# A change to a kernel

A Trainium2 kernel in Tile for eight cores. Each change is traced through the code before it is run; then its result is given, and at the end why.

## The inputs

From the reference program:

~~~python
kernel_name = 'mk_decoder_preln_d1_seqx_r4_8e9115'
~~~

The reference program's inputs, by name, type and shape, before any split over the cores:

~~~text
x: bfloat16 [2, 1024, 256]
ctx_1024: bfloat16 [2, 77, 256]
L0_attn_Wc_down: bfloat16 [256, 128]
L0_attn_Wq_up: bfloat16 [128, 256]
L0_attn_Wkv_up: bfloat16 [128, 32]
L0_attn_Wc_proj: bfloat16 [256, 256]
L0_xattn_W_qkv: bfloat16 [256, 768]
L0_xattn_b_qkv: bfloat16 [768]
L0_xattn_W_out: bfloat16 [256, 256]
L0_xattn_b_out: bfloat16 [256]
L0_ffn_gate_w: bfloat16 [14, 256]
L0_ffn_w1: bfloat16 [14, 256, 512]
L0_ffn_b1: bfloat16 [14, 512]
L0_ffn_w2: bfloat16 [14, 512, 256]
L0_ffn_b2: bfloat16 [14, 256]
~~~

## The kernel

This version passes the check below. Parts that the changes do not touch are left out, as marked.

~~~python
import numpy as np
# ... lines 2 to 13 stand in the diff
def kernel(tc, ins, outs):
    nc = tc.nc
    bf = ml_dtypes.bfloat16
    p = np.arange(128)
    mk = np.stack([np.where(p[:, None] <= 4 * np.arange(32)[None, :] + i, BIG, 0.0) for i in range(4)])
# ... lines 19 to 27 left out
    ):
        def c(shape, dt, name):
            return cst.tile(shape, dt, name=name)
        def smt():
            return ps.tile([128, 1024], F32, name="S", tag="S")
        def misc():
# ... lines 34 to 40 stand in the diff
            wcd = c([128, 2, 128], BF, "wcd")
            wqu = c([128, 256], BF, "wqu")
            wkvu = c([128, 32], BF, "wkvu")
            ident = c([128, 128], BF, "ident")
            gm = c([128, 8, 256], BF, "gm")
            cmask = c([128, 32], BF, "cmask")
            iota = c([128, 14], F32, "iota")
            xo = c([128, 2, 256], BF, "xo")
# ... lines 49 to 53 left out
            nc.sync.dma_start(out=xo[:], in_=xor_[bass.ds(i4, 1)].rearrange("o p t d -> p (o t) d"))
            nc.scalar.dma_start(out=xt[:, 0:4], in_=xr[:, 0:4])
            nc.scalar.dma_start(out=wqu[:], in_=ins["L0_attn_Wq_up"][:, :])
            wkvu_ = nc.sync.dma_start(out=wkvu[:], in_=ins["L0_attn_Wkv_up"][:, :])
            nc.sync.dma_start(out=xt[:, 4:8], in_=xr[:, 4:8])
            nc.sync.dma_start(out=cmask[:], in_=cmask_d[bass.ds(i4, 1)].rearrange("o p r -> p (o r)"))
            nc.scalar.preload_act_table_set("natural_log_exp_and_others")
            nc.gpsimd.memset(ident[:], 1.0)
            nc.gpsimd.affine_select(ident[:], ident[:], pattern=[[1, 128]], compare_op=OP.is_equal, fill=0.0,
                                    base=0, channel_multiplier=-1)
            gm8 = c([128, 8], F32, "gm8")
            nc.gpsimd.memset(gm8[:], 0.25)
            nc.gpsimd.affine_select(gm8[:], gm8[:], pattern=[[-16, 8]], compare_op=OP.is_ge, fill=0.0,
                                    base=0, channel_multiplier=1)
            nc.gpsimd.affine_select(gm8[:], gm8[:], pattern=[[16, 8]], compare_op=OP.is_ge, fill=0.0,
                                    base=15, channel_multiplier=-1)
            eps = c([128, 1], F32, "eps")
            nc.vector.memset(eps[:], 1e-5)
            ones = c([128, 256], BF, "ones")
            nc.vector.memset(ones[:], 1.0)
            zer = c([128, 272], BF, "zer")
            nc.vector.memset(zer[:], 0.0)
            for g in range(8):
                nc.vector.tensor_scalar(gm[:, g, :], ones[:], gm8[:, g:g + 1], None, op0=OP.mult)
            V = c([128, 8, 17], BF, "V")
            nc.gpsimd.memset(V[:, :, 16:17], 1.0)
            brow = c([128, 128], BF, "brow")
            nc.gpsimd.memset(brow[:], 0.0)
# ... lines 82 to 98 stand in the diff
            nc.sync.dma_start(out=brow[0:56, :], in_=ins["L0_ffn_b1"].rearrange("e (c p) -> (e c) p", p=128))
            nc.sync.dma_start(out=brow[56:60, :], in_=bq[0:512].rearrange("(c p) -> c p", p=128))
            nc.sync.dma_start(out=gw[0:14, :], in_=ins["L0_ffn_gate_w"][:, :])
            nc.sync.dma_start(out=wqkv[:], in_=ins["L0_xattn_W_qkv"].rearrange("(k p) d -> p k d", p=128))
            wcp = c([128, 2, 256], BF, "wcp")
# ... lines 104 to 110 left out
            nc.sync.dma_start(out=b2[0:14, :], in_=ins["L0_ffn_b2"][:, :])
            w1 = c([128, 14, 2, 512], BF, "w1")
            w2 = c([128, 14, 4, 256], BF, "w2")
            for e in range(0, 14, 2):
                nc.sync.dma_start(
                    out=w1[:, e:e + 2], in_=ins["L0_ffn_w1"][e:e + 2].rearrange("e (k p) f -> p e k f", p=128))
                nc.sync.dma_start(
                    out=w2[:, e:e + 2], in_=ins["L0_ffn_w2"][e:e + 2].rearrange("e (k p) d -> p e k d", p=128))
            def evac(eng, dst, src):
                if eng is nc.scalar:
# ... lines 121 to 232 stand in the diff
                pend = []
                nc.tensor.matmul(O[t][:, 0:272], zer[:, 0:128], zer[:, 0:272], start=True, stop=False, skip_group_check=True)
                def pv(j, gs):
                    for g in gs:
                        for h in (g, 8 + g):
                            nc.tensor.matmul(O[t][:, h * 17:(h + 1) * 17], PT[t, j][:, h, :], V[:, j, :],
                                             start=False, stop=(j == 4 * t + 3), skip_group_check=True)
                for j in range(4 * t + 4):
                    lo = max(0, 32 * (j - 4 * t))
                    w = 128 - lo
                    st = {128: 256, 96: 256, 64: 128, 32: 64}[w]
                    n = min(8, 1024 // st)
                    for g0 in range(0, 8, n):
# ... lines 246 to 252 stand in the diff
                            strip = PT[t, j][:].rearrange("p (c g) w -> p c g w", c=2)[:, :, g0:g0 + n, lo:lo + 32]
                            nc.vector.tensor_tensor(
                                strip, strip, cmask[:].unsqueeze(1).unsqueeze(1).to_broadcast([128, 2, n, 32]), op=OP.min)
                        for a in pend:
                            pv(*a)
                        pend = [(j, range(g0, g0 + n))]
                        yield
                for a in pend:
                    pv(*a)
# ... lines 262 to 269 stand in the diff
                nc.tensor.transpose(mb[:, 0:128], brow[:], ident[:])
# ... lines 271 to 283 stand in the diff
                for cc in range(2):
                    for k in range(2):
                        nc.tensor.matmul(m[:, cc * 77:(cc + 1) * 77], wqkv[:, k, 256 + cc * 128:256 + (cc + 1) * 128],
                                         ctxT[:, k, :], start=(k == 0), stop=(k == 1))
                for cc in range(2):
                    nc.vector.tensor_scalar(k2T[:, cc, :], m[:, cc * 77:(cc + 1) * 77], bT[:, 58 + cc:59 + cc], None, op0=OP.add)
                for cc in range(2):
                    nc.gpsimd.tensor_tensor(k2z[:, cc], k2T[:, cc, :].unsqueeze(1).to_broadcast([128, 8, 77]),
                                            gm[:, :, 0:77], op=OP.mult)
                yield
                m = misc()
                for k in range(2):
                    nc.tensor.matmul(m[0:77, 0:256], ctxT[:, k, :], wqkv[:, k, 512:768], start=(k == 0), stop=(k == 1))
# ... lines 297 to 335 stand in the diff
                for cc in range(2):
                    for k in range(2):
                        nc.tensor.matmul(m[:, cc * 128:(cc + 1) * 128], wqkv[:, k, cc * 128:(cc + 1) * 128], xT2[:, k, :],
                                         start=(k == 0), stop=(k == 1))
                for cc in range(2):
                    nc.vector.tensor_scalar(q2[:, cc, :], m[:, cc * 128:(cc + 1) * 128], bT[:, 56 + cc:57 + cc], None,
                                            op0=OP.add)
                yield
                P2 = w_([128, 16, 128], BF, "P2")
                for cc in range(2):
                    S = smt()
                    for g in range(8):
                        nc.tensor.matmul(S[0:77, g * 128:(g + 1) * 128], k2z[:, cc, g, :], q2[:, cc, :], start=True, stop=True)
                    nc.scalar.activation(P2[0:77, cc * 8:(cc + 1) * 8, :], S[0:77, :].rearrange("p (g w) -> p g w", g=8), AF.Exp)
                    yield
# ... lines 351 to 420 stand in the diff
                for _ in g:
                    k += 1
# ... lines 423 to 462 stand in the diff
            cc.remote_dma_broadcast_einops(every[:], mine[:].rearrange("p t d -> p (t d)"), remote_sem=recv, repeat="R p f -> S p R f")
            cc.wait_inc(recv, 16, acquire=[every[:]])
        ev = every[:].rearrange("p (b i) (t d) -> p b i t d", b=2, t=2)
        for b in range(2):
            for t in range(2):
                dst = out[b, t * 512:(t + 1) * 512, :].rearrange("(p i) d -> p i d", i=4)
                nc.sync.dma_start(out=dst, in_=ev[:, b, :, t, :])
~~~

## The check

Each version is built for the chip and then run in the instruction-level simulator with its race detector on. The run must end, and the outputs must be finite and agree with the reference within bounds. A version can fail by a data race, a semaphore race, a deadlock, NaN or inf, wrong values, a read of memory that it has not written, or a refusal by the build. The simulator fills memory that was never written with NaN and refuses most reads of bytes that still belong to an earlier tile. Tile gives a tile its slot at its first write; tiles of one tag take their slots in the order in which the code first writes them, while other ready work may be reordered; a deadlock over slots is found when the kernel is built.

## Change 1, to the kernel above

~~~diff
--- before.py
+++ after.py
@@ -2,12 +2,16 @@
 import ml_dtypes
 import concourse.bass as bass
 from concourse import mybir
+from concourse.dve_ops import TENSOR_ADD_SAT
 BF = mybir.dt.bfloat16
 F32 = mybir.dt.float32
 U16 = mybir.dt.uint16
 AF = mybir.ActivationFunctionType
 OP = mybir.AluOpType
 AX = mybir.AxisListType
+I32 = mybir.dt.int32
+F16 = mybir.dt.float16
+ET = mybir.EngineType
 BIG = 3.0e38
 def input_shard_spec():
     return {"x": ("core_a", None, None), "ctx_1024": ("core_a", None, None)}
@@ -34,7 +38,6 @@
             return ps.tile([128, 512], F32, name="M", tag="M")
         def w_(shape, dt, name):
             return wk.tile(shape, dt, name=name, tag=name)
-        ET = mybir.EngineType
         with tc.manual_schedule():
             xt = c([128, 8, 256], BF, "xt")
             xr = x[0].rearrange("(j p) d -> p j d", p=128)
@@ -82,17 +85,34 @@
             gw = c([128, 256], BF, "gw")
             nc.gpsimd.memset(gw[:], 0.0)
             PT = {}
-            for t in range(2):
-                for j in range(4 * t + 4):
-                    PT[t, j] = c([128, 16, 128], BF, f"PT{t}_{j}")
+            for j in range(4):
+                PT[0, j] = PT[1, 4 + j] = c([128, 16, 128], BF, f"PTd{j}")
+            PT[1, 0] = PT[1, 2] = c([128, 16, 128], BF, "PTa")
+            PT[1, 1] = PT[1, 3] = c([128, 16, 128], BF, "PTb")
             for jj in range(1, 4):
                 nc.gpsimd.memset(PT[0, jj][:, :, 0:32 * jj], 0.0)
             b2 = c([128, 256], BF, "b2")
             nc.gpsimd.memset(b2[:], 0.0)
             nc.gpsimd.iota(iota[:], pattern=[[1, 14]], base=0, channel_multiplier=0,
                            allow_small_or_imprecise_dtypes=True)
-            for jj in range(1, 4):
-                nc.gpsimd.memset(PT[1, 4 + jj][:, :, 0:32 * jj], 0.0)
+            iota5 = c([128, 512], F16, "iota5")
+            xg = c([128, 2, 768], BF, "xg")
+            yT_ = c([128, 2, 768], BF, "yT_")
+            xe = [c([128, 2, 256], BF, f"xe{i}") for i in range(4)]
+            ye = [c([128, 2, 256], BF, f"ye{i}") for i in range(2)]
+            hT = [c([128, 4, 256], BF, f"hT{i}") for i in range(2)]
+            identf = c([128, 128], F32, "identf")
+            tri = c([128, 128], BF, "tri")
+            V2 = c([128, 16, 17], BF, "V2")
+            nc.gpsimd.memset(V2[:, :, 16:17], 1.0)
+            nc.gpsimd.tensor_copy(identf[:], ident[:])
+            nc.gpsimd.memset(tri[:], 1.0)
+            nc.gpsimd.affine_select(tri[:], tri[:], pattern=[[1, 128]], compare_op=OP.is_gt, fill=0.0,
+                                    base=0, channel_multiplier=-1)
+            nc.gpsimd.iota(iota5[:], pattern=[[1, 512]], base=0, channel_multiplier=0, allow_small_or_imprecise_dtypes=True)
+            nc.gpsimd.memset(xg[:, :, 512:768], 0.0)
+            nc.gpsimd.memset(ye[0][:], 0.0)
+            nc.gpsimd.memset(ye[1][:], 0.0)
             wqkv = c([128, 2, 768], BF, "wqkv")
             ctxs = c([128, 256], BF, "ctxs")
             nc.sync.dma_start(out=ctxs[0:77, :], in_=ctx[0])
@@ -121,112 +141,186 @@
                     eng.copy(dst, src)
                 else:
                     eng.tensor_copy(dst, src)
-            def ln_stats(src):
-                st = w_([128, 6], F32, "st")
-                mv = w_([128, 2], F32, "mv")
-                nc.vector.bn_stats(st[:], src)
-                nc.vector.bn_aggr(mv[:], st[:])
-                l = w_([128, 1], F32, "lnl")
-                r = w_([128, 1], F32, "lnr")
-                nc.scalar.activation(l[:], mv[:, 1:2], AF.Ln, bias=eps[:])
-                nc.scalar.activation(r[:], l[:], AF.Exp, scale=-0.5)
-                return mv, r
-            def layer_norm(src, dst):
-                mv, r = ln_stats(src)
-                nc.vector.tensor_scalar(dst, src, mv[:, 0:1], r[:], op0=OP.subtract, op1=OP.mult)
-            def transp2(src, dst, eng):
-                m = misc()
-                mb = m[:].bitcast(BF).rearrange("p (a b) -> p a b", b=128)
+            def rstd_of(dst, var, tmp):
+                nc.scalar.activation(tmp, var, AF.Ln, bias=eps[:])
+                nc.scalar.activation(dst, tmp, AF.Exp, scale=-0.5)
+            xT = c([128, 2, 1024], BF, "xT")
+            stx = c([128, 10, 6], F32, "stx")
+            mvx = c([128, 10, 2], F32, "mvx")
+            rsx = c([128, 10], F32, "rsx")
+            lnx = c([128, 10], F32, "lnx")
+            Krep = c([128, 8, 8, 16], BF, "Krep")
+            kv_ = c([128, 8, 32], F32, "kv_")
+            KT = [c([128, 2, 128], BF, f"KT{j}") for j in range(4)]
+            qz = [c([128, 8, 2, 128], BF, f"qz{t}") for t in range(2)]
+            wsum = c([128, 1], F32, "wsum")
+            wcT = c([128, 256], BF, "wcT")
+            nmean = c([128, 1], F32, "nmean")
+            wcTc = c([128, 256], BF, "wcTc")
+            wqc = c([128, 2, 256], BF, "wqc")
+            wkv = c([128, 2, 32], BF, "wkv")
+            def kt(j):
+                return KT[j // 2][:, j % 2, :]
+            def bn(i):
+                src = xt[:, i, :] if i < 8 else xo[:, i - 8, :]
+                nc.vector.bn_stats(stx[:, i, :], src)
+            def ag(i):
+                nc.vector.bn_aggr(mvx[:, i, :], stx[:, i, :])
+            def xtr(j0):
+                m = misc()
+                mb = m[:].bitcast(BF)[:, 0:512].rearrange("p (k j b) -> p k j b", k=2, j=2)
+                for jj in range(2):
+                    for k in range(2):
+                        nc.tensor.transpose(mb[:, k, jj, :], xt[:, j0 + jj, k * 128:(k + 1) * 128], ident[:])
+                return mb
+            def xtr_evac(eng, mb, j0):
+                evac(eng, xT[:, :, j0 * 128:(j0 + 2) * 128], mb.rearrange("p k j b -> p k (j b)"))
+            def kvmm(j0, n):
+                m = misc()
+                mk_ = m[:, 0:32 * n].rearrange("p (j d) -> p j d", j=n)
+                for jj in range(n):
+                    j = j0 + jj
+                    for k in range(2):
+                        nc.tensor.matmul(mk_[:, jj, :], xT[:, k, j * 128:(j + 1) * 128], wkv[:, k, :],
+                                         start=(k == 0), stop=(k == 1))
+                return mk_
+            def krep(eng, src, j0, n):
+                for jj in range(n):
+                    j = j0 + jj
+                    eng.tensor_scalar(Krep[:, j], src[:, jj, 0:16].unsqueeze(1).to_broadcast([128, 8, 16]),
+                                      rsx[:, j:j + 1], None, op0=OP.mult)
+                eng.tensor_tensor(V[:, j0:j0 + n, 0:16], src[:, :, 16:32],
+                                  rsx[:, j0:j0 + n].unsqueeze(2).to_broadcast([128, n, 16]), op=OP.mult)
+            def krepT(j0):
+                m = misc()
+                mb = m[:].bitcast(BF)[:, 0:256].rearrange("p (j b) -> p j b", j=2)
+                for jj in range(2):
+                    nc.tensor.transpose(mb[:, jj, :], Krep[:, j0 + jj].rearrange("p g d -> p (g d)"), ident[:])
+                return mb
+            def own_tr(t):
+                m = misc()
+                mb = m[:].bitcast(BF)[:, 0:256].rearrange("p (k b) -> p k b", k=2)
+                for k in range(2):
+                    nc.tensor.transpose(mb[:, k, :], xo[:, t, k * 128:(k + 1) * 128], ident[:])
+                return mb
+            def qmm(xoT):
+                m = misc()
+                for k in range(2):
+                    nc.tensor.matmul(m[:, 0:256], xoT[:, k, :], wqc[:, k, :], start=(k == 0), stop=(k == 1))
+                return m[:, 0:256]
+            def tr2(src):
+                m = misc()
+                mb = m[:].bitcast(BF)[:, 0:256].rearrange("p (k b) -> p k b", k=2)
                 for k in range(2):
                     nc.tensor.transpose(mb[:, k, :], src[:, k * 128:(k + 1) * 128], ident[:])
-                evac(eng, dst, mb[:, 0:2, :])
+                return mb
+            def qzmul(t, qT, eng, g, n=2):
+                eng.tensor_tensor(
+                    qz[t][:, g:g + n].rearrange("p g c r -> p g (c r)"),
+                    qT[:].rearrange("p c r -> p (c r)").unsqueeze(1).to_broadcast([128, n, 256]),
+                    gm[:, g:g + n, :], op=OP.mult)
             m = misc()
             mb = m[:].bitcast(BF)
             for k in range(2):
                 nc.tensor.transpose(mb[:, k * 128:(k + 1) * 128], wcd[:, k, :], ident[:])
-            wsum = c([128, 1], F32, "wsum")
-            wcT = c([128, 256], BF, "wcT")
             nc.scalar.activation(wcT[:], mb[:, 0:256], AF.Copy, accum_out=wsum[:])
-            nmean = c([128, 1], F32, "nmean")
             nc.vector.tensor_scalar(nmean[:], wsum[:], 1.0 / 256, None, op0=OP.mult)
-            wcTc = c([128, 256], BF, "wcTc")
+            bn(0)
             nc.vector.tensor_scalar(wcTc[:], wcT[:], nmean[:], None, op0=OP.subtract)
-            wqc = c([128, 2, 256], BF, "wqc")
+            t01 = xtr(0)
             m = misc()
             for k in range(2):
-                nc.tensor.matmul(m[:, k * 256:(k + 1) * 256], wcT[:, k * 128:(k + 1) * 128], wqu[:], start=True, stop=True)
+                nc.tensor.matmul(m[:, k * 256:(k + 1) * 256], wcTc[:, k * 128:(k + 1) * 128], wqu[:], start=True, stop=True)
             nc.scalar.copy(wqc[:], m[:].rearrange("p (k d) -> p k d", k=2))
-            wkv = c([128, 2, 32], BF, "wkv")
+            bn(8)
+            xtr_evac(nc.vector, t01, 0)
             m = misc()
             for k in range(2):
                 nc.tensor.matmul(m[:, k * 32:(k + 1) * 32], wcTc[:, k * 128:(k + 1) * 128], wkvu[:], start=True, stop=True)
+            ot = own_tr(0)
             nc.vector.tensor_copy(wkv[:], m[:, 0:64].rearrange("p (k d) -> p k d", k=2))
-            qz = {}
-            def queries(t, ev):
-                xno = w_([128, 256], BF, "xno")
-                layer_norm(xo[:, t, :], xno[:])
-                yield
-                xnoT = w_([128, 2, 128], BF, "xnoT")
-                transp2(xno[:], xnoT[:], ev)
-                yield
+            ag(0)
+            ag(8)
+            xoT = w_([128, 2, 128], BF, "xoT")
+            nc.vector.tensor_copy(xoT[:], ot)
+            bn(1)
+            mk01 = kvmm(0, 2)
+            q_ps = qmm(xoT)
+            ag(1)
+            rstd_of(rsx[:, 8:9], mvx[:, 8, 1:2], lnx[:, 8:9])
+            rstd_of(rsx[:, 0:2], mvx[:, 0:2, 1], lnx[:, 0:2])
+            qn = w_([128, 256], BF, "qn")
+            nc.scalar.activation(qn[:], q_ps, AF.Copy, scale=rsx[:, 8:9])
+            krep(nc.vector, mk01, 0, 2)
+            kt_ = krepT(0)
+            qt_ = tr2(qn)
+            qT = w_([128, 2, 128], BF, "qT")
+            nc.scalar.copy(qT[:], qt_)
+            nc.vector.tensor_copy(KT[0][:], kt_)
+            qzmul(0, qT, nc.vector, 0)
+            qzmul(0, qT, nc.vector, 2)
+            qzmul(0, qT, nc.gpsimd, 6)
+            qzmul(0, qT, nc.vector, 4)
+            def kv23():
+                mb = xtr(2)
+                xtr_evac(nc.vector, mb, 2)
+                bn(2)
+                bn(3)
+                ag(2)
+                ag(3)
+                yield
+                rstd_of(rsx[:, 2:4], mvx[:, 2:4, 1], lnx[:, 2:4])
+                mk_ = kvmm(2, 2)
+                krep(nc.vector, mk_, 2, 2)
+                yield
+                mb = krepT(2)
+                nc.vector.tensor_copy(KT[1][:], mb)
+                yield
+            def q1():
+                ot = own_tr(1)
+                xoT = w_([128, 2, 128], BF, "xoT")
+                nc.vector.tensor_copy(xoT[:], ot)
+                bn(9)
+                ag(9)
+                yield
+                q_ps = qmm(xoT)
+                rstd_of(rsx[:, 9:10], mvx[:, 9, 1:2], lnx[:, 9:10])
+                qn = w_([128, 256], BF, "qn")
+                nc.vector.tensor_scalar(qn[:], q_ps, rsx[:, 9:10], None, op0=OP.mult)
+                yield
+                qt_ = tr2(qn)
                 qT = w_([128, 2, 128], BF, "qT")
-                m = misc()
-                for cc in range(2):
-                    for k in range(2):
-                        nc.tensor.matmul(m[:, cc * 128:(cc + 1) * 128], wqc[:, k, cc * 128:(cc + 1) * 128], xnoT[:, k, :],
-                                         start=(k == 0), stop=(k == 1))
-                evac(ev, qT[:], m[:, 0:256].rearrange("p (k d) -> p k d", k=2))
-                yield
-                qz[t] = c([128, 8, 2, 128], BF, f"qz{t}")
-                for g in range(0, 8, 2):
-                    nc.vector.tensor_tensor(
-                        qz[t][:, g:g + 2].rearrange("p g c r -> p g (c r)"),
-                        qT[:].rearrange("p c r -> p (c r)").unsqueeze(1).to_broadcast([128, 2, 256]),
-                        gm[:, g:g + 2, :], op=OP.mult)
-                yield
-            xT = c([128, 2, 1024], BF, "xT")
-            st8 = c([128, 8, 6], F32, "st8")
-            mv8 = c([128, 8, 2], F32, "mv8")
-            rs8 = c([128, 8], F32, "rs8")
-            ln8 = c([128, 8], F32, "ln8")
-            Krep = c([128, 8, 8, 16], BF, "Krep")
-            KT = [c([128, 128], BF, f"KT{j}") for j in range(8)]
-            def keys(h, ev):
-                m = misc()
-                mb = m[:].bitcast(BF).rearrange("p (k j b) -> p k j b", k=2, j=4)
-                for jj in range(4):
-                    for k in range(2):
-                        nc.tensor.transpose(mb[:, k, jj, :], xt[:, 4 * h + jj, k * 128:(k + 1) * 128], ident[:])
-                evac(ev, xT[:, :, h * 512:(h + 1) * 512], mb.rearrange("p k j b -> p k (j b)"))
-                yield
-                hs = slice(4 * h, 4 * h + 4)
-                for jj in range(4):
-                    j = 4 * h + jj
-                    nc.vector.bn_stats(st8[:, j, :], xt[:, j, :])
-                    nc.vector.bn_aggr(mv8[:, j, :], st8[:, j, :])
-                nc.scalar.activation(ln8[:, hs], mv8[:, hs, 1], AF.Ln, bias=eps[:])
-                nc.scalar.activation(rs8[:, hs], ln8[:, hs], AF.Exp, scale=-0.5)
-                yield
-                m = misc()
-                mk_ = m[:, 0:128].rearrange("p (j d) -> p j d", j=4)
-                for jj in range(4):
-                    j = 4 * h + jj
-                    for k in range(2):
-                        nc.tensor.matmul(mk_[:, jj, :], xT[:, k, j * 128:(j + 1) * 128], wkv[:, k, :],
-                                         start=(k == 0), stop=(k == 1))
-                for jj in range(4):
-                    j = 4 * h + jj
-                    nc.vector.tensor_scalar(Krep[:, j], mk_[:, jj, 0:16].unsqueeze(1).to_broadcast([128, 8, 16]),
-                                            rs8[:, j:j + 1], None, op0=OP.mult)
-                nc.vector.tensor_tensor(V[:, hs, 0:16], mk_[:, :, 16:32],
-                                        rs8[:, hs].unsqueeze(2).to_broadcast([128, 4, 16]), op=OP.mult)
-                yield
-                m = misc()
-                mb = m[:].bitcast(BF).rearrange("p (j b) -> p j b", j=8)
-                for jj in range(4):
-                    nc.tensor.transpose(mb[:, jj, :], Krep[:, 4 * h + jj].rearrange("p g d -> p (g d)"), ident[:])
-                for jj in range(4):
-                    evac(ev, KT[4 * h + jj][:], mb[:, jj, :])
+                nc.vector.tensor_copy(qT[:], qt_)
+                for g in (0, 2):
+                    qzmul(1, qT, nc.vector, g)
+                for g in (4, 6):
+                    qzmul(1, qT, nc.gpsimd, g)
+                yield
+            def kv47():
+                mb = xtr(4)
+                xtr_evac(nc.vector, mb, 4)
+                bn(4)
+                bn(5)
+                yield
+                mb = xtr(6)
+                xtr_evac(nc.vector, mb, 6)
+                bn(6)
+                bn(7)
+                yield
+                for j in range(4, 8):
+                    ag(j)
+                mk_ = kvmm(4, 4)
+                nc.vector.tensor_copy(kv_[:, 4:8], mk_)
+                yield
+                rstd_of(rsx[:, 4:8], mvx[:, 4:8, 1], lnx[:, 4:8])
+                krep(nc.gpsimd, kv_[:, 4:8], 4, 4)
+                yield
+                yield
+                mb = krepT(4)
+                nc.vector.tensor_copy(KT[2][:], mb)
+                yield
+                mb = krepT(6)
+                nc.vector.tensor_copy(KT[3][:], mb)
                 yield
             O = [po.tile([128, 512], F32, name=f"O{t}") for t in range(2)]
             def attn(t):
@@ -246,7 +340,7 @@
                         S = smt()
                         Sv = S[:, 0:n * st].rearrange("p (g s) -> p g s", g=n)[:, :, 0:2 * w]
                         for q in range(n):
-                            nc.tensor.matmul(Sv[:, q, :], KT[j][:], qz[t][:, g0 + q, :, lo:128], start=True, stop=True)
+                            nc.tensor.matmul(Sv[:, q, :], kt(j), qz[t][:, g0 + q, :, lo:128], start=True, stop=True)
                         dst = PT[t, j][:].rearrange("p (c g) w -> p g c w", c=2)[:, g0:g0 + n, :, lo:128]
                         nc.scalar.activation(dst, Sv.rearrange("p g (c w) -> p g c w", c=2), AF.Exp)
                         if j >= 4 * t:
@@ -262,8 +356,7 @@
                 yield
             bT = c([128, 60], F32, "bT")
             k2z = c([128, 2, 8, 77], BF, "k2z")
-            V2 = c([128, 16, 17], BF, "V2")
-            gT = c([128, 2, 14], BF, "gT")
+            gT = c([128, 2, 14], F32, "gT")
             def xprep():
                 m = misc()
                 mb = m[:].bitcast(BF)
@@ -271,13 +364,9 @@
                 for k in range(2):
                     nc.tensor.transpose(mb[:, 128 + k * 128:128 + k * 128 + 77], ctxs[0:77, k * 128:(k + 1) * 128],
                                         ident[0:77, 0:77])
-                for k in range(2):
-                    nc.tensor.transpose(mb[:, 384 + k * 128:384 + (k + 1) * 128], gw[:, k * 128:(k + 1) * 128], ident[:])
                 nc.vector.tensor_copy(bT[:], mb[:, 0:60])
                 ctxT = c([128, 2, 77], BF, "ctxT")
                 nc.vector.tensor_copy(ctxT[:], mb[:, 128:384].rearrange("p (k b) -> p k b", k=2)[:, :, 0:77])
-                nc.vector.tensor_copy(gT[:], mb[:, 384:640].rearrange("p (k b) -> p k b", k=2)[:, :, 0:14])
-                nc.gpsimd.memset(V2[:, :, 16:17], 1.0)
                 yield
                 k2T = c([128, 2, 77], BF, "k2T")
                 m = misc()
@@ -297,39 +386,67 @@
                 nc.vector.tensor_tensor(V2[0:77, :, 0:16], m[0:77, 0:256].rearrange("p (h d) -> p h d", h=16),
                                         bvb[0:77].rearrange("p (h d) -> p h d", h=16), op=OP.add)
                 yield
+            def gprep():
+                gsum = c([128, 1], F32, "gsum")
+                nc.vector.reduce_sum(gsum[:], gw[:], axis=AX.X)
+                gmn = c([128, 1], F32, "gmn")
+                nc.vector.tensor_scalar(gmn[:], gsum[:], 1.0 / 256, None, op0=OP.mult)
+                gwc = c([128, 256], F32, "gwc")
+                nc.vector.tensor_scalar(gwc[:], gw[:], gmn[:], None, op0=OP.subtract)
+                yield
+                m = misc()
+                for k in range(2):
+                    nc.tensor.transpose(m[:, k * 128:(k + 1) * 128], gwc[:, k * 128:(k + 1) * 128], identf[:])
+                nc.vector.tensor_copy(gT[:], m[:, 0:256].rearrange("p (k b) -> p k b", k=2)[:, :, 0:14])
+                yield
             x1 = c([128, 2, 256], F32, "x1")
             x2 = c([128, 2, 256], F32, "x2")
             x1b = c([128, 2, 256], F32, "x1b")
-            xnT = c([128, 2, 256], BF, "xnT")
-            acc = c([128, 2, 256], F32, "acc")
-            wgt = c([128, 2, 128], F32, "wgt")
-            wgb = c([128, 2, 128], BF, "wgb")
-            nc.gpsimd.memset(wgb[:], 0.0)
+            hh = c([128, 2, 256], F32, "hh")
+            hb = c([128, 2, 256], F32, "hb")
+            xnb = c([128, 2, 256], BF, "xnb")
+            rzs = c([128, 4, 16], F32, "rzs")
+            OH = c([128, 2, 2, 14], BF, "OH")
+            GT = c([128, 2, 2, 14], BF, "GT")
+            fi = c([128, 2, 2], F32, "fi")
+            wts = c([128, 2, 2], F32, "wts")
             mine = c([128, 2, 256], BF, "mine")
-            def chain(t):
-                def normalize(Oap):
+            P = O[0][:, 384:440]
+            def ln_rstd(src, name):
+                st = w_([128, 6], F32, "st")
+                mv = w_([128, 2], F32, "mv")
+                nc.vector.bn_stats(st[:], src)
+                nc.vector.bn_aggr(mv[:], st[:])
+                return mv
+            def chain(t, ev):
+                def normalize(Oap, idx):
                     Ov = Oap.rearrange("p (h d) -> p h d", h=16)
-                    rz = w_([128, 16], F32, "rz")
-                    nc.vector.reciprocal(rz[:], Ov[:, :, 16])
+                    rz = rzs[:, idx, :]
+                    nc.vector.reciprocal(rz, Ov[:, :, 16])
                     y = w_([128, 16, 16], BF, "y")
-                    nc.vector.tensor_tensor(y[:], Ov[:, :, 0:16], rz[:].unsqueeze(2).to_broadcast([128, 16, 16]), op=OP.mult)
+                    nc.vector.tensor_tensor(y[:], Ov[:, :, 0:16], rz.unsqueeze(2).to_broadcast([128, 16, 16]), op=OP.mult)
                     return y
-                y = normalize(O[t][:, 0:272])
-                yield
+                y = normalize(O[t][:, 0:272], t)
+                yield
+                mb = tr2(y[:].rearrange("p h d -> p (h d)"))
                 yT = w_([128, 2, 128], BF, "yT")
-                transp2(y[:].rearrange("p h d -> p (h d)"), yT[:], nc.vector)
+                evac(ev, yT[:], mb)
                 yield
                 m = misc()
                 for k in range(2):
                     nc.tensor.matmul(m[:, 0:256], yT[:, k, :], wcp[:, k, :], start=(k == 0), stop=(k == 1))
                 nc.vector.tensor_tensor(x1[:, t], m[:, 0:256], xo[:, t], op=OP.add)
                 nc.gpsimd.tensor_tensor(x1b[:, t], x1[:, t], bob[:], op=OP.add)
-                yield
+                mv = ln_rstd(x1[:, t], "a")
+                yield
+                r = w_([128, 2], F32, "r")
+                rstd_of(r[:, 0:1], mv[:, 1:2], r[:, 1:2])
                 xn = w_([128, 256], BF, "xn")
-                layer_norm(x1[:, t], xn[:])
-                yield
+                nc.vector.tensor_scalar(xn[:], x1[:, t], mv[:, 0:1], r[:, 0:1], op0=OP.subtract, op1=OP.mult)
+                yield
+                mb = tr2(xn)
                 xT2 = w_([128, 2, 128], BF, "xT2")
-                transp2(xn[:], xT2[:], nc.vector)
+                evac(ev, xT2[:], mb)
                 yield
                 q2 = w_([128, 2, 128], BF, "q2")
                 m = misc()
@@ -351,70 +468,69 @@
                 m = misc()
                 for h in range(16):
                     nc.tensor.matmul(m[:, h * 17:(h + 1) * 17], P2[0:77, h, :], V2[0:77, h, :], start=True, stop=True)
-                y = normalize(m[:, 0:272])
-                yield
+                y = normalize(m[:, 0:272], 2 + t)
+                yield
+                mb = tr2(y[:].rearrange("p h d -> p (h d)"))
                 yT = w_([128, 2, 128], BF, "yT")
-                transp2(y[:].rearrange("p h d -> p (h d)"), yT[:], nc.vector)
+                evac(ev, yT[:], mb)
                 yield
                 m = misc()
                 for k in range(2):
                     nc.tensor.matmul(m[:, 0:256], yT[:, k, :], wout[:, k, :], start=(k == 0), stop=(k == 1))
                 nc.vector.tensor_tensor(x2[:, t], m[:, 0:256], x1b[:, t], op=OP.add)
                 yield
-                layer_norm(x2[:, t], acc[:, t])
-                yield
-                xh = w_([128, 256], BF, "xh")
-                nc.vector.tensor_copy(xh[:], acc[:, t])
-                xl = w_([128, 256], BF, "xl")
-                nc.vector.tensor_tensor(xl[:], acc[:, t], xh[:], op=OP.subtract)
-                transp2(xh[:], xnT[:, :, t * 128:(t + 1) * 128], nc.vector)
-                xlT = w_([128, 2, 128], BF, "xlT")
-                transp2(xl[:], xlT[:], nc.vector)
-                yield
-                m = misc()
-                for k in range(2):
-                    nc.tensor.matmul(m[:, 0:14], xnT[:, k, t * 128:(t + 1) * 128], gT[:, k, :], start=(k == 0), stop=False)
-                for k in range(2):
-                    nc.tensor.matmul(m[:, 0:14], xlT[:, k, :], gT[:, k, :], start=False, stop=(k == 1))
+                m = misc()
+                for k in range(2):
+                    nc.tensor.transpose(m[:, k * 128:(k + 1) * 128], x2[:, t, k * 128:(k + 1) * 128], identf[:])
+                x2T = w_([128, 256], F32, "x2T")
+                evac(ev, x2T[:], m[:, 0:256])
+                mv = ln_rstd(x2[:, t], "b")
+                yield
+                m = misc()
+                for k in range(2):
+                    nc.tensor.matmul(m[:, 0:14], x2T[:, k * 128:(k + 1) * 128], gT[:, k, :], start=(k == 0), stop=(k == 1))
                 lg = w_([128, 14], F32, "lg")
                 nc.vector.tensor_copy(lg[:], m[:, 0:14])
+                r = w_([128, 2], F32, "r2")
+                rstd_of(r[:, 0:1], mv[:, 1:2], r[:, 1:2])
                 yield
                 m8 = w_([128, 8], F32, "m8")
                 i8 = w_([128, 8], U16, "i8")
                 nc.vector.max(m8[:], lg[:])
                 nc.vector.max_index(i8[:], m8[:], lg[:])
-                fi = w_([128, 2], F32, "fi")
-                nc.vector.tensor_copy(fi[:], i8[:, 0:2])
+                nc.vector.tensor_copy(fi[:, t, :], i8[:, 0:2])
+                io = iota[:].unsqueeze(1).to_broadcast([128, 2, 14])
+                fb = fi[:, t, :].unsqueeze(2).to_broadcast([128, 2, 14])
+                nc.vector.tensor_tensor(OH[:, t], io, fb, op=OP.is_equal)
+                nc.vector.tensor_tensor(GT[:, t], io, fb, op=OP.is_gt)
+                yield
+                if t == 0:
+                    nc.tensor.matmul(P[:, 0:56], zer[:, 0:128], zer[:, 0:56], start=True, stop=False, skip_group_check=True)
+                for k in range(2):
+                    nc.tensor.matmul(P[:, 14 * t:14 * t + 14], tri[:], OH[:, t, k, :], start=False, stop=False, skip_group_check=True)
+                    nc.tensor.matmul(P[:, 42:56], ones[:, 0:128], OH[:, t, k, :], start=False, stop=(t == 1), skip_group_check=True)
+                    if t == 0:
+                        nc.tensor.matmul(P[:, 14:28], ones[:, 0:128], OH[:, t, k, :], start=False, stop=False, skip_group_check=True)
+                    nc.tensor.matmul(P[:, 0:42], ones[:, 0:128], GT[:, t, k, :].unsqueeze(1).to_broadcast([128, 3, 14]),
+                                     start=False, stop=(t == 1), skip_group_check=True)
+                yield
+                nc.vector.tensor_scalar(xnb[:, t], x2[:, t], mv[:, 0:1], r[:, 0:1], op0=OP.subtract, op1=OP.mult)
                 nm = w_([128, 1], F32, "nm")
-                nc.vector.tensor_scalar(nm[:], m8[:, 0:1], -1.0, None, op0=OP.mult)
+                nc.vector.tensor_scalar(nm[:], m8[:, 0:1], r[:, 0:1], -1.0, op0=OP.mult, op1=OP.mult)
+                yield
                 ee = w_([128, 14], F32, "ee")
                 zz = w_([128, 1], F32, "zz")
-                nc.scalar.activation(ee[:], lg[:], AF.Exp, bias=nm[:], accum_out=zz[:])
-                o0 = w_([128, 14], F32, "o0")
-                nc.vector.tensor_scalar(o0[:], iota[:], fi[:, 0:1], None, op0=OP.is_equal)
-                o1 = w_([128, 14], F32, "o1")
-                nc.vector.scalar_tensor_tensor(o1[:], iota[:], fi[:, 1:2], o0[:], op0=OP.is_equal, op1=OP.add)
-                yield
-                pm = w_([128, 14], F32, "pm")
-                nc.vector.tensor_tensor(pm[:], ee[:], o1[:], op=OP.mult)
-                sm = w_([128, 1], F32, "sm")
-                nc.vector.reduce_sum(sm[:], pm[:], axis=AX.X)
+                e2 = w_([128, 2], F32, "e2")
+                s2 = w_([128, 1], F32, "s2")
+                nc.scalar.activation(ee[:], lg[:], AF.Exp, bias=nm[:], scale=r[:, 0:1], accum_out=zz[:])
+                nc.scalar.activation(e2[:], m8[:, 0:2], AF.Exp, bias=nm[:], scale=r[:, 0:1], accum_out=s2[:])
+                yield
+                nc.gpsimd.tensor_scalar(hh[:, t], x2[:, t], mv[:, 0:1], r[:, 0:1], op0=OP.subtract, op1=OP.mult)
                 dn = w_([128, 1], F32, "dn")
-                nc.vector.tensor_scalar(dn[:], zz[:], 1e-10, sm[:], op0=OP.mult, op1=OP.max)
+                nc.vector.tensor_scalar(dn[:], zz[:], 1e-10, s2[:], op0=OP.mult, op1=OP.max)
                 rd = w_([128, 1], F32, "rd")
                 nc.vector.reciprocal(rd[:], dn[:])
-                nc.vector.tensor_scalar(wgt[:, t, 0:14], pm[:], rd[:], None, op0=OP.mult)
-                nc.vector.tensor_copy(wgb[:, t, 0:14], wgt[:, t, 0:14])
-                yield
-                wT = w_([128, 128], BF, "wT")
-                m = misc()
-                mb = m[:].bitcast(BF)
-                nc.tensor.transpose(mb[:, 0:128], wgb[:, t, :], ident[:])
-                nc.vector.tensor_copy(wT[:], mb[:, 0:128])
-                yield
-                m = misc()
-                nc.tensor.matmul(m[:, 0:256], wT[:], b2[:], start=True, stop=True)
-                nc.vector.tensor_tensor(acc[:, t], acc[:, t], m[:, 0:256], op=OP.add)
+                nc.vector.tensor_scalar(wts[:, t, :], e2[:], rd[:], None, op0=OP.mult)
                 yield
             def run(g, n=None):
                 k = 0
@@ -423,40 +539,171 @@
                     if n is not None and k >= n:
                         return True
                 return False
-            def weave(a, b, na=1, nb=1):
-                la = lb = True
-                while la or lb:
-                    if la:
-                        la = run(a, na)
-                    if lb:
-                        lb = run(b, nb)
+            def weave(*gs):
+                live = [[g, n] for g, n in gs]
+                while live:
+                    live = [[g, n] for g, n in live if run(g, n)]
             def seq(*gs):
                 for g in gs:
                     yield from g
-            weave(keys(0, nc.scalar), queries(0, nc.scalar))
-            weave(attn(0), seq(queries(1, nc.vector), keys(1, nc.vector), xprep()), 1, 2)
-            weave(attn(1), chain(0), 1, 1)
-            run(chain(1))
-            for e in range(14):
+            def delay(k, g):
+                for _ in range(k):
+                    yield
+                yield from g
+            a0 = attn(0)
+            run(a0, 1)
+            weave((seq(kv23(), q1()), 1), (a0, 1))
+            ch0 = chain(0, nc.vector)
+            oth = seq(xprep(), kv47(), gprep())
+            a1 = attn(1)
+            more = True
+            while more:
+                more = run(a1, 1)
+                run(oth, 2)
+                run(ch0, 1)
+            run(oth)
+            ch1 = chain(1, nc.scalar)
+            weave((ch1, 1), (ch0, 1))
+            cn = c([1, 2, 14], I32, "cn")
+            nc.vector.tensor_scalar(cn[:, 0, :], P[0:1, 42:56], 1.0, None, op0=OP.max)
+            prod = c([128, 2, 2, 14], F32, "prod")
+            nc.vector.tensor_tensor(prod[:], OH[:], P[:, 0:28].rearrange("p (t e) -> p t e", t=2).unsqueeze(2).to_broadcast([128, 2, 2, 14]), op=OP.mult)
+            nc.vector.tensor_copy(cn[:, 1, :], P[0:1, 28:42])
+            sl = c([128, 4], F32, "sl")
+            nc.vector.reduce_sum(sl[:], prod[:].rearrange("p t c e -> p (t c) e"), axis=AX.X)
+            Sm = c([128, 4, 512], BF, "Sm")
+            for q in range(4):
+                nc.vector.tensor_scalar(Sm[:, q, :], iota5[:], sl[:, q:q + 1], None, op0=OP.is_equal)
+            why = "a core has 256 tokens, so a count is at most 256 and an offset at most 512"
+            def load(eng_t, row, e0, e1, mx):
+                _, v = nc.values_load_multi_w_load_instructions(
+                    cn[:, row, e0:e1], engines=[eng_t], min_val=1 - row, max_val=mx, skip_runtime_bounds_check_because=why)
+                return list(v)
+            peN = [nc.tensor.shape_register(i) for i in range(14)]
+            peB = [nc.tensor.shape_register(14 + i) for i in range(14)]
+            acH = [nc.scalar.shape_register(i) for i in range(14)]
+            acY = [nc.scalar.shape_register(14 + i) for i in range(14)]
+            NP, NA, FD = [], [], []
+            def regs_pe(e0, e1):
+                NP.extend(load(ET.PE, 0, e0, e1, 256))
+                for e in range(e0, e1):
+                    nc.tensor.move_shape([peN[e], peB[e]], [[(1, NP[e])], [(0, NP[e])]])
+            def regs_act(e0, e1):
+                NA.extend(load(ET.Activation, 0, e0, e1, 256))
+                for e in range(e0, e1):
+                    nc.scalar.move_shape([acH[e], acY[e]], [[(1, NA[e]), (256, 4)], [(1, NA[e]), (256, 2)]])
+            def regs_dve(e0, e1):
+                FD.extend(load(ET.DVE, 1, e0, e1, 512))
+            xgp = smt()
+            for q in range(4):
+                for dc in range(2):
+                    nc.tensor.matmul(xgp[:, dc * 512:(dc + 1) * 512], xnb[:, q // 2, dc * 128:(dc + 1) * 128], Sm[:, q, :],
+                                     start=(q == 0), stop=(q == 3))
+            regs_pe(0, 4)
+            nc.scalar.copy(xg[:, 0, 0:512], xgp[:, 0:512])
+            nc.vector.tensor_copy(xg[:, 1, 0:512], xgp[:, 512:1024])
+            regs_act(0, 4)
+            regs_dve(0, 4)
+            hs, yes = {}, {}
+            def st0(e):
+                nc.vector.tensor_copy(xe[e % 4][:], xg[:, :, bass.ds(FD[e], 256)])
+            def st1(e):
                 S = smt()
                 for fc in range(4):
+                    o = S[:, fc * 256:(fc + 1) * 256].shape_from_register(peN[e])
                     for k in range(2):
-                        nc.tensor.matmul(S[:, fc * 256:(fc + 1) * 256], w1[:, e, k, fc * 128:(fc + 1) * 128], xnT[:, k, :],
-                                         start=(k == 0), stop=(k == 1))
-                hT = w_([128, 4, 256], BF, "hT")
-                for fc in range(4):
-                    nc.scalar.activation(hT[:, fc, :], S[:, fc * 256:(fc + 1) * 256], AF.Gelu, bias=bT[:, e * 4 + fc:e * 4 + fc + 1])
-                m = misc()
+                        nc.tensor.matmul(o, w1[:, e, k, fc * 128:(fc + 1) * 128], xe[e % 4][:, k, :].shape_from_register(peN[e]),
+                                         start=(k == 0), stop=False)
+                    nc.tensor.matmul(o, brow[:], ident[:, 4 * e + fc:4 * e + fc + 1].to_broadcast([128, 256]).shape_from_register(peB[e]),
+                                     start=False, stop=True)
+                nc.scalar.activation(hT[e % 2][:].shape_from_register(acH[e]),
+                                     S[:].rearrange("p (c n) -> p c n", c=4).shape_from_register(acH[e]), AF.Gelu)
+            def st2(e):
+                m = misc()
+                mv_ = m[:].rearrange("p (c n) -> p c n", c=2)
+                for dc in range(2):
+                    o = mv_[:, dc, :].shape_from_register(peN[e])
+                    for fc in range(4):
+                        nc.tensor.matmul(o, w2[:, e, fc, dc * 128:(dc + 1) * 128], hT[e % 2][:, fc, :].shape_from_register(peN[e]),
+                                         start=(fc == 0), stop=(fc == 3))
+                nc.scalar.activation(ye[e % 2][:].shape_from_register(acY[e]), mv_.shape_from_register(acY[e]), AF.Copy)
+            def st3(e):
+                nc.vector.tensor_copy(yT_[:, :, bass.ds(FD[e], 256)], ye[e % 2][:])
+            G = c([128, 2, 512], BF, "G")
+            Ga = c([128, 2, 512], BF, "Ga")
+            wTs = c([128, 2, 128], BF, "wTs")
+            wgb = c([128, 2, 128], BF, "wgb")
+            GTs = c([128, 2, 4, 128], BF, "GTs")
+            wpr = c([128, 2, 2, 14], F32, "wpr")
+            def side():
                 for t in range(2):
-                    for fc in range(4):
-                        nc.tensor.matmul(m[:, t * 256:(t + 1) * 256], hT[:, fc, t * 128:(t + 1) * 128], w2[:, e, fc, :],
-                                         start=(fc == 0), stop=(fc == 3))
+                    nc.vector.tensor_scalar(Ga[:, t], Sm[:, 2 * t], wts[:, t, 0:1], None, op0=OP.mult)
+                    nc.vector.scalar_tensor_tensor(G[:, t], Sm[:, 2 * t + 1], wts[:, t, 1:2], Ga[:, t], op0=OP.mult, op1=OP.add)
+                    yield
+                    m = misc()
+                    mb = m[:].bitcast(BF)[:, 0:512].rearrange("p (c b) -> p c b", c=4)
+                    for q in range(4):
+                        nc.tensor.transpose(mb[:, q, :], G[:, t, q * 128:(q + 1) * 128], ident[:])
+                    nc.vector.tensor_copy(GTs[:, t], mb)
+                    yield
+                nc.gpsimd.memset(wgb[:], 0.0)
+                nc.gpsimd.tensor_tensor(wpr[:], OH[:], wts[:].unsqueeze(3).to_broadcast([128, 2, 2, 14]), op=OP.mult)
+                nc.gpsimd.tensor_tensor(wgb[:, :, 0:14], wpr[:, :, 0], wpr[:, :, 1], op=OP.add)
+                yield
+                m = misc()
+                mb = m[:].bitcast(BF)[:, 0:256].rearrange("p (c b) -> p c b", c=2)
                 for t in range(2):
-                    nc.vector.scalar_tensor_tensor(acc[:, t], m[:, t * 256:(t + 1) * 256], wgt[:, t, e:e + 1], acc[:, t],
-                                                   op0=OP.mult, op1=OP.add)
+                    nc.tensor.transpose(mb[:, t, :], wgb[:, t, :], ident[:])
+                nc.vector.tensor_copy(wTs[:], mb)
+                yield
+                m = misc()
+                for t in range(2):
+                    nc.tensor.matmul(m[:, t * 256:(t + 1) * 256], wTs[:, t, :], b2[:], start=True, stop=True)
+                nc.vector.tensor_tensor(hb[:], m[:].rearrange("p (t d) -> p t d", t=2), hh[:], op=OP.add)
+                yield
+            sd = side()
+            st0(0)
+            st0(1)
+            st0(2)
+            st1(0)
+            regs_dve(4, 8)
+            regs_act(4, 8)
+            regs_pe(4, 8)
+            for e in range(14):
+                if e == 2:
+                    regs_dve(8, 12)
+                    regs_act(8, 12)
+                    regs_pe(8, 12)
+                if e == 4:
+                    regs_dve(12, 14)
+                    regs_act(12, 14)
+                    regs_pe(12, 14)
+                if e + 3 < 14:
+                    st0(e + 3)
+                if e < 13:
+                    st1(e + 1)
+                st2(e)
+                if e >= 1:
+                    st3(e - 1)
+                if e >= 4:
+                    run(sd, 1)
+            run(sd)
+            st3(13)
+            S = smt()
+            sb = S[:].bitcast(BF)[:, 0:1024].rearrange("p (q d) -> p q d", q=4)
+            for q in range(4):
+                for dc in range(2):
+                    nc.tensor.transpose(sb[:, q, dc * 128:(dc + 1) * 128], yT_[:, dc, q * 128:(q + 1) * 128], ident[:])
+            yn = c([128, 4, 256], BF, "yn")
+            nc.scalar.copy(yn[:, 0:2], sb[:, 0:2])
+            nc.vector.tensor_copy(yn[:, 2:4], sb[:, 2:4])
+            res = c([128, 2, 256], F32, "res")
             for t in range(2):
-                nc.vector.tensor_scalar(acc[:, t], acc[:, t], 100.0, -100.0, op0=OP.min, op1=OP.max)
-                nc.vector.tensor_tensor(mine[:, t], acc[:, t], x2[:, t], op=OP.add)
+                m = misc()
+                for q in range(4):
+                    nc.tensor.matmul(m[:, 0:256], GTs[:, t, q, :], yn[:, q, :], start=(q == 0), stop=(q == 3))
+                nc.vector.custom_op(TENSOR_ADD_SAT, out=res[:, t], in0=m[:, 0:256], in1=hb[:, t], s0=100.0, s1=-100.0)
+                nc.vector.tensor_tensor(mine[:, t], res[:, t], x2[:, t], op=OP.add)
         every = c([128, 8, 512], BF, "every")
         with tc.collective(replica_groups=[list(range(8))], shared_outs=[every[:]], sems=1) as cc:
             (recv,) = cc.sems
~~~

### Trace

1. Hunks in order.
- Imports: TENSOR_ADD_SAT, I32, F16 and ET at module level.
- PT: twelve tiles become six, with aliases. New SBUF tiles in this hunk are iota5, xg, yT_, xe, ye, hT, identf, tri; V2 is moved here.
- Prologue: generators keys/queries become kv23, q1, kv47 plus straight code; tag M is used through helpers; KT becomes four tiles of two blocks.
- attn: `kt(j)`. xprep loses the gate transposes; gprep is added, in fp32.
- chain: fp32 router, OH/GT, and P = `O[0][:, 384:440]`, which lies in O0's bank.
- Tail: the dense expert loop becomes a gathered one with registers cn, shape registers, Sm, and a combine through GTs.

2. Do the PT aliases keep their zeros? For t=0, block j has lo=32j; for t=1, block 4+j has lo=32j as well. The memset covers `0:32*jj` and exp writes only `lo:128`, so the zeros survive into PT[1, 4+j]. PTa serves j=0 and j=2: pv(0) is emitted, through pend, no later than j=1's first group, before j=2's exp. Tile orders the reuse of one tile. No fault here.

3. Centring. `wcTc` now feeds wqc as well, and xo is transposed raw. Since wcTc subtracts the mean over d, x@Wc equals (x-mean)@W, and `scale=rsx[:, 8:9]` supplies rstd per token. The pointer scale on an ACTIVATE is an ordinary operand by the Trainium skill's ScalarE page. The values agree.

4. M slots: how many misc tiles are open at once? wcd's tile is read by wcT before t01. t01 and wqc's m make two; both are read before wkv's m and ot, which make two. Then mk01 and q_ps, then kt_ and qt_. Inside generators every misc tile is read before its yield. M's bufs is in left-out lines; two suffice, and the old transp2 gives no evidence for a lower or higher number. Nothing visible needs three.

5. Is KT written before attn reads it? `run(a0, 1)` takes j=0, g0=0 with KT[0]. Weave round 1: kv23 part 1, a0 j=0 g0=4. Round 2: krep(2,3), a0 j=1 g0=0. Round 3: KT[1], a0 j=1 g0=4. Round 4: a0 j=2 reads KT[1], written. q1 ends within the same weave, so qz[1] exists for a1.
a1 yields 2 for each of j=0..5, 1 for j=6, 1 for j=7, 1 at the end: 15. j=4 falls in iteration 9. oth advances 2 per iteration: xprep 3, kv47 reaches KT[2] at yield 9 and KT[3] at 10, so iteration 5. Written in time.

6. ch0 during a1: 16 iterations give 16 advances. xprep's k2z is done in iteration 1 and V2 in 2; stage 7 uses q2 and stage 9 V2. gprep ends at yield 12, iteration 6; the logits with gT come at advance 13. All precede their reads. P's opening matmul is advance 15 of ch0, so it comes before ch1 starts at all.

7. Does P's `start=True` destroy O[0]? The PSUM page says first_mm clears the bits of the whole bank, not data. O[0]'s sums finished in a0 and `normalize(O[t][:, 0:272], t)` read them at advance 1. After it, columns 0:56 of P have set bits and zeros, and later matmuls with start=False add. No other first_mm falls in that bank, since a1 uses O[1].
Contents: tri[p,i]=1 for i>p, giving earlier-token rank; GT adds the offset to 0:42; t=0's totals go to 14:28; counts to 42:56. Slot = offset + rank, unique because a token's two experts differ. Integers up to 512 are exact in fp32 PSUM.

8. chain's work tiles with both chains alive: ch0 has advances 17 and 18 left. ch1 writes tag mv in its third advance, after ch0's `hh` read. r2 and lg of ch1 come at 13. So even one slot per tag gives no cycle.

9. Router: gwc is centred in fp32, `identf` is written by gpsimd earlier, and x2T is fp32. Logits lack rstd, a positive per-token factor, so top-2 stands; `scale=r[:, 0:1]` and nm = -m8·r restore it in the softmax. e2/dn equals the old pm/dn. Both router operands of each matmul are F32, so dtypes match.

10. Gather: xgp accumulates over q in two halves of 512 columns, one bank each, so interleaved groups do not clear each other. iota5 in F16 holds 0..511 exactly. xg 512:768 is zeroed, and `bass.ds(FD[e], 256)` with FD ≤ 512 stays inside 768.

11. Registers: e=0 uses 0..3 loaded before; `regs_*(4, 8)` precede st0(3), st0(4) and st1(4) (e=3). 8..11 load at e=2, before st0(8) at e=5. 12..13 load at e=4, before st0(12) at e=9. The last, st1(13) at e=12, is covered. Whether 28 shape registers per engine exist is not stated by the Trainium skill, and no printed line limits it.

12. st1 with shape registers: two fc share each bank; fc=1's start comes after fc=0's third, closing matmul, so no partial sum is lost. Bias: `brow` with ident column 4e+fc picks row 4e+fc, inside 0:56; peB has step 0. ACT reads 4×NA columns at step 256, exactly those PE wrote, since NP and NA come from one cn row. hT is never zeroed; is a tail read? st2 reads hT through peN only, so no. xe is fully written.

13. st2/st3: ye was zeroed at the start; only NA columns are rewritten, so its tail is old but finite. st3 writes 256 columns at FD[e] in ascending e, and the next expert begins at FD[e]+count, overwriting the tail. An empty expert computes one column, overwritten too. Offsets cover 0..511 in full; FD+256 ≤ 768. At e=13 the last `st3(13)` follows the loop. ye[e%2] is rewritten by st2(e+2), after st3(e). xe[(e+3)%4] was last read by st1(e-1). Both orders hold.

14. side: seven yields against ten calls, then `run(sd)`. GTs, wTs and hb are complete before the combine. b2's rows beyond 14 are zeroed. GpSimd touches wgb, wpr, OH, wts, kv_, hh, all SBUF, so its lack of PSUM access is respected. custom_op takes one PSUM input and one SBUF input, which the one-PSUM-input rule of VectorE allows; its body is not printed.

15. Space: PT loses 24 KiB, and the new tiles total roughly the same order; w1 and w2 are 56 KiB together. It is likely still within the limit.

16. Weighing: no step left an open fault. The riskiest new access is the register-sized read of S and hT, where a wider count would meet unwritten bytes; `peN` and `acH` built from the same cn row close it. Remaining doubt lies in shape-register capacity and TENSOR_ADD_SAT, both unseen. The forecast is a pass.

Verdict before the run: it passes the check (chance of passing: 76 in 100).

### Result

The version passed the check.

## Why change 1 passed

A near version read memory that it had not written, or went out of bounds:

~~~text
concourse.bass_interp.WorkerFailure: Worker process crashed during simulation: 1 (exit code 1), 2 (exit code 1), 3 (exit code 1), 4 (exit code 1), 5 (exit code 1), 6 (exit code 1), 7 (exit code 1), 8 (exit code 1)
Worker 1 raised RuntimeError: Attempt to read data for sbuf tensor bT_301 (id: 73) accessed memory that's uninitialized
(The other workers' errors are in this exception's `raised`, and on stderr.)
~~~

From that version to this one:

~~~diff
--- before.py
+++ after.py
@@ -387,4 +387,5 @@
                                         bvb[0:77].rearrange("p (h d) -> p h d", h=16), op=OP.add)
                 yield
+            def gprep():
                 gsum = c([128, 1], F32, "gsum")
                 nc.vector.reduce_sum(gsum[:], gw[:], axis=AX.X)
@@ -554,10 +555,10 @@
             weave((seq(kv23(), q1()), 1), (a0, 1))
             ch0 = chain(0, nc.vector)
-            oth = seq(kv47(), xprep())
+            oth = seq(xprep(), kv47(), gprep())
             a1 = attn(1)
             more = True
             while more:
                 more = run(a1, 1)
-                run(oth, 1)
+                run(oth, 2)
                 run(ch0, 1)
             run(oth)
~~~

It could most easily have broken in the hand-made emission order, because a generator's position decides whether a constant is written before it is read. The rule comes from the code and the message: a read emitted before any write meets uninitialised bytes.

`chain(0)` reads `bT[:, 56 + cc:57 + cc]` in its sixth advance, so in iteration 6 of `while more:`. `xprep` writes `bT` before its first yield.

In the near version `oth = seq(kv47(), xprep())` ran with `run(oth, 1)`. `kv47` has seven yields, so `bT` was written only in iteration 8. The run reported `sbuf tensor bT_301` as uninitialized. The message names no reader; the only other read of `bT`, the `k2T` add in `xprep`, follows the write, so it was this `q2` add.

Now `seq(xprep(), kv47(), gprep())` with `run(oth, 2)` writes `bT` and `k2z` in iteration 1 and `V2` in iteration 2, against reads at advances 6, 7 and 9.

The doubled pace matters too. `KT[2]` comes at yield 9, hence iteration 5, and `attn(1)` reaches j=4 in iteration 9. At one yield per iteration `KT[2]` would be written in iteration 9 after `run(a1, 1)` had already read it (not run).

On a chip. No chip run of this version is shown, and a pass in the simulator leaves that open.

The trace in hindsight. The forecast was right. Steps 5 and 6 decided it: `KT[3]` at yield 10 falls in iteration 5, and `xprep` finishes in iteration 2. Step 6 names `k2z` and `V2` but not `bT`; `bT` is written before the first yield of `xprep`, so also in iteration 1.

Step 13: "An empty expert computes one column, overwritten too" is false for an empty expert 13. Its offset is 512 and nothing overwrites that column; it does no harm, since only columns 0 to 511 of `yT_` are read.

Step 4 rested on the left-out bufs of M, step 11 on the number of shape registers, step 14 on the unprinted body of TENSOR_ADD_SAT. The result settles those for this build and simulator.

To carry over. When a change interleaves Python generators by yield counts, count for each shared constant the iteration that emits its write and the one that emits its first read, including which generator runs first within an iteration.
